# A change to a kernel

A Trainium2 kernel in Tile. Each change is traced through the code before it is run; then its result is given, and at the end why.

## The inputs

From the reference program:

~~~python
kernel_name = 'mk_macaron_d4_jaxref_r8_82cc13'
~~~

The reference program's inputs, by name, type and shape:

~~~text
L0_attn_x: float32 [2, 512, 256]
L0_attn_q_w: float32 [256, 256]
L0_attn_k_w: float32 [256, 256]
L0_attn_v_w: float32 [256, 256]
L0_attn_g_w: float32 [256, 256]
L0_attn_out_w: float32 [256, 256]
L0_attn_fc1_w: float32 [256, 1024]
L0_attn_fc1_b: float32 [1024]
L0_attn_fc2_w: float32 [1024, 256]
L0_attn_fc2_b: float32 [256]
L0_attn_retn_norm_w: float32 [256]
L0_attn_final_norm_w: float32 [256]
L0_ffn_wg_router: float32 [32, 256]
L0_ffn_w_gate: float32 [32, 256, 176]
L0_ffn_w_up: float32 [32, 256, 176]
L0_ffn_w_down: float32 [32, 176, 256]
L0_ffn_ws_gate: float32 [256, 352]
L0_ffn_ws_up: float32 [256, 352]
L0_ffn_ws_down: float32 [352, 256]
L1_attn_Wq: float32 [256, 256]
L1_attn_bq: float32 [256]
L1_attn_Wk: float32 [256, 256]
L1_attn_bk: float32 [256]
L1_attn_Wv: float32 [256, 256]
L1_attn_bv: float32 [256]
L1_attn_Wo: float32 [256, 256]
L1_attn_bo: float32 [256]
L1_attn_Wi: float32 [256, 1]
L1_attn_bi: float32 [1]
L1_ffn_weight: float32 [256, 256]
L1_ffn_bias: float32 [256]
L2_attn_W_in: float32 [256, 1288]
L2_attn_conv_w: float32 [768, 4]
L2_attn_conv_b: float32 [768]
L2_attn_dt_bias: float32 [8]
L2_attn_A_log: float32 [8]
L2_attn_D_param: float32 [8]
L2_attn_norm_w: float32 [512]
L2_attn_W_out: float32 [512, 256]
L2_ffn_wg: float32 [256, 8]
L2_ffn_W: float32 [8, 256, 256]
L2_ffn_b: float32 [8, 256]
L3_attn_in_proj_w: float32 [256, 8512]
L3_attn_conv_w: float32 [4352, 4]
L3_attn_conv_b: float32 [4352]
L3_attn_dt_bias: float32 [64]
L3_attn_A_log: float32 [64]
L3_attn_D_param: float32 [64]
L3_attn_norm_w: float32 [4096]
L3_attn_out_proj_w: float32 [4096, 256]
L3_ffn_gate_w: float32 [8, 256]
L3_ffn_w1: float32 [8, 256, 176]
L3_ffn_w2: float32 [8, 176, 256]
L3_ffn_w3: float32 [8, 256, 176]
L3_ffn_sw1: float32 [256, 176]
L3_ffn_sw2: float32 [176, 256]
L3_ffn_sw3: float32 [256, 176]
~~~

## The kernel

This version passes the check below. Parts that the changes do not touch are left out, as marked.

~~~python
from contextlib import ExitStack, contextmanager, nullcontext
from functools import partial
from itertools import groupby
import numpy as np
import concourse.bass as bass
import concourse.tile as tile
from concourse import mybir
F32 = mybir.dt.float32
AF = mybir.ActivationFunctionType
ALU = mybir.AluOpType
AX = mybir.AxisListType
I32 = mybir.dt.int32
PSUM = bass.MemoryType.PSUM
DRAM = bass.MemoryType.DRAM
P = 128
B, S, D = 2, 512, 256
T = B * S
NC = T // P
# ... lines 19 to 24 left out
def _const_array():
    p = np.arange(P)[:, None]
    f = np.arange(P)[None, :]
    parts = {
        "ident": (p == f),
        "le": np.concatenate([p <= f, np.ones((P, S - P), bool)], 1),
        "gt": (p > f),
        "lt": (p < f),
        "hm": (p // DH == np.arange(8)[None, :]),
        "desc": np.broadcast_to(8 - np.arange(8)[None, :], (P, 8)),
        "jrow": np.broadcast_to(np.arange(S)[None, :], (P, S)),
        "icol": np.arange(NC)[None, :] * P + p,
        "before": np.concatenate([np.ones((P, S - P)), p > f, np.zeros((P, S - P))], 1),
        "weight": np.where(p == P - 1, 1.0 + S - P, 1.0),
        "own": (p // 16 % 2 == np.arange(2)[None, :]),
        "own4": (p // 8 % 4 == np.arange(4)[None, :]),
    }
    at, out = 0, []
    for k, v in parts.items():
        v = np.asarray(v, np.float32)
        _CST[k] = (at, v.shape[1])
        at += v.shape[1]
        out.append(v)
    return np.ascontiguousarray(np.concatenate(out, 1))
def _retention_tables():
    angle = (1.0 / 10000.0 ** np.linspace(0.0, 1.0, DH // 2)).astype(np.float32)
    ang = (np.arange(S, dtype=np.float32)[:, None] * np.repeat(angle, 2)[None, :]).astype(np.float64)
    sin, cos = np.sin(ang), np.cos(ang)
    sign = np.where(np.arange(DH) % 2 == 0, -1.0, 1.0)
    i = np.arange(S, dtype=np.float64)[:, None]
    decay = np.log(1.0 - 2.0 ** (-5.0 - np.arange(NH, dtype=np.float64)))[None, :]
    norm = np.sqrt(np.cumsum(np.exp(i * decay), 0))
    qf = np.exp(i * decay) / norm
    kf = np.exp(-i * decay) * DH**-0.5
    tabs = []
    for base in (cos, sin * sign):
        rows = [(base[:, None, :] * g[:, :, None]).reshape(S, D) for g in (qf, kf)]
        tabs.append(np.concatenate(rows, 1))
    t = np.stack(tabs, 1).reshape(CB, P, 2, 2 * D).transpose(1, 0, 2, 3)
    return np.ascontiguousarray(t.reshape(P, -1), np.float32)
_const_array()
class Carve:
    def __init__(self, *flats):
        self.flats, self.at, self.made = flats, [0] * len(flats), {}
    def tile(self, shape, dtype, name):
        if name not in self.made:
            n = int(np.prod(shape[1:]))
            i = next(i for i, f in enumerate(self.flats) if self.at[i] + n <= f.shape[1])
            t = self.flats[i][: shape[0], self.at[i] : self.at[i] + n]
            self.at[i] += n
            if len(shape) == 3:
                t = t.rearrange("p (a b) -> p a b", b=shape[2])
            self.made[name] = t
        return self.made[name]
class Route:
    def __init__(self, net, sb, xT, xn, pre, names, E, F, K, FS, PER, tiles, cap, r, scores, scale):
        self.net, self.sb, self.xT, self.xn = net, sb, xT, xn
        self.xns = [xn[c // CB][:, c % CB, :] for c in range(NC)]
        self.E, self.K, self.cap, self.r, self.scores = E, K, cap, r, scores
        a = net.a
        net.calls += 1
        self.table = net.dram.tile([T, D + E], F32, name=f"table{net.calls}")
        self.rows = net.dram.tile([r * T, D], F32, name=f"rows{net.calls}")
        self.rv = self.rows.rearrange("(c p n) d -> c p n d", p=P, n=r)
        self.tv = self.table[:, :D].rearrange("(b c p) d -> b p c d", p=P, b=B)
        self.m = sb.tile([P, NC], F32, name="m")
        self.s = sb.tile([P, NC, E], F32, name="lg")
        self.mask = sb.tile([P, NC, E], F32, name="tk_mask")
        self.router, self.shared = a[pre + names[0]], [a[pre + n] for n in names[4:]] + [FS]
        self.turned, self.scored, self.chosen = set(), set(), set()
        self.blocks, self.scales = None, {}
    def load(self):
        self.w = self.sb.tile([self.E, D], F32, name="router")
        self.net.nc.sync.dma_start(self.w, self.router)
    def weights(self, psum):
        self.rT = self.net.router_weights(self.sb, psum, self.w, self.E)
    def clear(self):
        nc = self.net.nc
        zero = self.sb.tile([P, D], F32, name="zero")
        nc.gpsimd.memset(zero, 0.0)
        for c in range(NC):
            nc.sync.dma_start(self.rv[c, :, : self.K, :], zero.unsqueeze(1).to_broadcast([P, self.K, D]))
    def measure(self, c):
        self.scales[c] = self.net.scale(self.sb, f"r{c}", c)
    def centre(self, c):
        self.net.centre(self.xns[c], c, *self.scales.pop(c))
    def norm(self, c):
        self.measure(c)
        self.centre(c)
    def turn(self, c, psum):
        pt = psum.tile([P, KD, P], F32, tag="mm", name="pt_r")
        for k in range(KD):
            self.net.nc.tensor.transpose(pt[:, k, :], self.xns[c][:, k * P : (k + 1) * P], self.net.ident)
        self.net.nc.scalar.copy(self.xT[:, :, c * P : (c + 1) * P], pt)
    def logit(self, c, psum):
        ps = psum.tile([P, self.E], F32, tag="mm", name="ps_lg")
        for k in range(KD):
            self.net.nc.tensor.matmul(
                ps, self.xT[:, k, c * P : (c + 1) * P], self.rT[:, k, :], start=(k == 0), stop=(k == KD - 1)
            )
        self.net.nc.vector.tensor_copy(self.s[:, c, :], ps)
        self.turned.add(c // CB)
    def score(self, b):
        if b not in self.scored:
            self.scored.add(b)
            bs = slice(b * CB, (b + 1) * CB)
            self.scores(self.s[:, bs], self.m[:, bs])
    def choose(self, b):
        if b not in self.chosen:
            self.chosen.add(b)
            bs = slice(b * CB, (b + 1) * CB)
            self.net.topk(self.sb, self.mask[:, bs], self.s[:, bs], self.E, self.K, b)
    def store(self, b, engine):
        engine.dma_start(self.tv[b], self.xn[b])
class Net:
    def __init__(self, ctx, tc, a, out):
        self.ctx, self.tc, self.nc, self.a, self.out = ctx, tc, tc.nc, a, out
        self.keep = ctx.enter_context(tc.tile_pool(name="keep", bufs=1))
        self.wpool = ctx.enter_context(tc.tile_pool(name="weights", bufs=5))
        self.dram = ctx.enter_context(tc.tile_pool(name="hbm", bufs=1, space=DRAM))
        self.turn, self.calls = 0, 0
        self.route = self.late = None
        self.pending = {}
        self.ahead = None
        nc = self.nc
        self.x = self.keep.tile([P, NC, D], F32, name="x")
        for b in range(B):
            nc.sync.dma_start(
                self.x[:, b * CB : (b + 1) * CB, :], a["L0_attn_x"][b].rearrange("(c p) d -> p c d", p=P)
            )
        n = sum(v[1] for v in _CST.values())
        cst = self.keep.tile([P, n], F32, name="cst")
        at = sum(_CST[k][1] for k in ("ident", "le"))
        nc.scalar.dma_start(cst[:, :at], a["cst"][:, :at])
        nc.scalar.dma_start(cst[:, at:], a["cst"][:, at:])
# ... lines 160 to 206 left out
    def settle(self, b, n=CB, psum=None):
        parts = self.pending.get(b, [])
        while len(parts) > CB - n:
            parts.pop(0)(psum)
        if not parts:
# ... lines 212 to 271 left out
    def layernorm_T(self, es, psum):
        xT, self.turned = self.turned, None
        early = xT is not None
        if self.late:
            xT = self.lateT
        elif not early:
            xT = es.enter_context(self.tc.tile_pool(name="xT", bufs=1)).tile([P, KD, T], F32, name="xT")
        p = es.enter_context(self.tc.tile_pool(name="ln", bufs=1))
        made = {}
        def normed():
            return self.laten if self.late else p.tile([P, CB, D], F32, tag="xn", name="xn")
        def measure(b):
            made[b] = self.scales(p, b)
# ... lines 285 to 288 left out
        def row(b):
            if b == 0 and early:
# ... lines 291 to 294 left out
            measure(b)
# ... lines 296 to 317 left out
        return xT, row, measure, norm, turn
# ... lines 319 to 326 left out
    def topk(self, pool, out, s, e, k, b):
# ... lines 328 to 334 left out
        thr = m8[:, :, k - 1 : k].to_broadcast([P, CB, e])
# ... lines 336 to 341 left out
        nc.vector.tensor_tensor(cum, cum, need.unsqueeze(2).to_broadcast([P, CB, e]), ALU.is_le)
# ... lines 343 to 412 left out
    def comb_transposed(self, pool, psum, comb, groups):
        ct = pool.tile([8, groups, T], F32, name="combT")
# ... lines 415 to 423 left out
    def slots(self, sb, tp, psM, mask, e, cap, r):
# ... lines 425 to 437 left out
        nc.vector.tensor_tensor(row, row, first.unsqueeze(2).to_broadcast([P, NC, e]), ALU.add)
# ... lines 439 to 441 left out
        nc.vector.scalar_tensor_tensor(keep, pos[:, :NC, :], float(cap), mask, ALU.is_lt, ALU.mult)
# ... lines 443 to 452 left out
    def slot_lists(self, sb, tp, bank, hl, row, r, e0, hi, pad, tag=None):
        nc = self.nc
        LO, CT = 32, 32
# ... lines 456 to 502 left out
        parts = [partial(low, j) for j in range(LO)] + [partial(high, j) for j in range(hi)] + [meet]
        return {e0 + i: (get, put, i * nt) for i in range(G)}, parts
    def experts_sparse(self, ew, ps, xes, table, rows, lists, w, ex, f, tiles, beside=(), ahead=4, wp=None, done=None):
# ... lines 506 to 510 left out
        def load(e):
            t = wp.tile([P, 2 * (KD * f + D)], F32, tag="wo", name="wo") if wp else self.w("we")
            wgu = t[:, : 2 * KD * f].rearrange("p (n k f) -> p n k f", k=KD, n=2)
            wd = t[:FH, 2 * KD * f : 2 * KD * f + 2 * D].rearrange("p (q d) -> p q d", q=2)
            nc.sync.dma_start(wgu[:, 0], g[e].rearrange("(p k) f -> p k f", k=KD))
            nc.sync.dma_start(wgu[:, 1], up[e].rearrange("(p k) f -> p k f", k=KD))
            nc.sync.dma_start(wd, down[e].rearrange("(p q) d -> p q d", q=2))
            self.loaded.append(self.last_on("SP"))
            return wgu, wd
        def gather(n, e, js):
            xe = xes[n % len(xes)]
            get, _, at = lists[e]
            for i, j in enumerate(js):
                nc.gpsimd.indirect_dma_start(
# ... lines 525 to 528 left out
                    bounds_check=T - 1,
# ... lines 530 to 566 left out
        def down_(n, e, js, hT, wd):
# ... lines 568 to 573 left out
                        py[:, i, :], hT[:, q, i * P : (i + 1) * P], wd[:, q, :], start=(q == 0), stop=(q == 1)
                    )
            self.evac(y, py)
            _, put, at = lists[e]
            for i, j in enumerate(js):
                put_rows = nc.gpsimd.indirect_dma_start(
                    rows,
                    bass.IndirectOffsetOnAxis(put[:, at + j : at + j + 1], 0),
                    y[:, i, :],
                    None,
                    bounds_check=last,
                    oob_is_err=False,
                )
                for other in self.puts:
                    self.tc.declare_no_dep(put_rows.ins, other.ins, reason="no two slots have one row")
                for other in self.taken:
                    self.tc.declare_no_dep(put_rows.ins, other, reason="lower ranks than this expert can have")
                self.puts.append(put_rows)
            if done and js[-1] == tiles[-1]:
                done(e)
        units = [(e, tiles[i : i + 2]) for e in ex for i in range(0, len(tiles), 2)]
        N = len(units)
        st, held = {}, {}
        def fetch(n):
            e, js = units[n]
            if e not in held:
                held[e] = load(e)
            st[n] = [held[e], gather(n, e, js)]
        for n in range(min(ahead, N)):
            fetch(n)
        for n in range(N + 2):
            if n + ahead < N:
                fetch(n + ahead)
            if n < N and n != 1:
                st[n].append(turn_x(n, st[n][1], len(units[n][1])))
            if 0 <= n - 2 < N:
                st[n - 2].append(turn_h(n - 2, st[n - 2][3], len(units[n - 2][1])))
            if 0 <= n - 1 < N:
                (wgu, _), xe, xeT = st[n - 1][:3]
                e, js = units[n - 1]
                st[n - 1].append(hidden(n - 1, e, xe, xeT, wgu, len(js)))
            if n == 1 and n < N:
                st[n].append(turn_x(n, st[n][1], len(units[n][1])))
            if 0 <= n - 2 < N:
                down_(n - 2, *units[n - 2], st[n - 2][4], st[n - 2][0][1])
                del st[n - 2]
            for _ in range(min(4, len(beside))):
                beside.pop(0)()
    def moe(self, pre, names, E, F, K, FS, PER, tiles, cap, r, scores, scale):
        nc, tc, a = self.nc, self.tc, self.a
        _, wg, wu, wd, sg, su, sd = (a[pre + n] for n in names)
        RW = D + E
        early = K - max(1, K // 3)
        route, self.route = self.route, None
        with ExitStack() as es:
            lists = es.enter_context(tc.tile_pool(name="f0li", bufs=1))
            xes = [lists.tile([P, 2, RW], F32, name=f"xe{i}") for i in range(6)]
            for t in xes:
                nc.gpsimd.memset(t, 0.0)
            with ExitStack() as fs:
                psA = fs.enter_context(tc.tile_pool(name="f0a", bufs=2, space=PSUM))
                psM = fs.enter_context(tc.tile_pool(name="f0m", bufs=4, space=PSUM))
                psL = fs.enter_context(tc.tile_pool(name="f0l", bufs=2, space=PSUM))
                work = fs.enter_context(tc.tile_pool(name="f0w", bufs=2))
                sb = fs.enter_context(tc.tile_pool(name="f0", bufs=1))
                with tc.tile_pool(name="ln", bufs=1) as lp:
                    new = route is None
                    if new:
                        xT = sb.tile([P, KD, T], F32, name="xT")
                        xn = [lp.tile([P, CB, D], F32, name=f"xn{b}") for b in range(B)]
                        route = Route(self, sb, xT, xn, pre, names, E, F, K, FS, PER, tiles, cap, r, scores, scale)
                        route.load()
                        route.weights(psM)
                    xT, s, m, mask, table, rows = route.xT, route.s, route.m, route.mask, route.table, route.rows
                    tail = {}
                    left = [b for b in range(B) if b not in route.turned]
                    with self.in_order(tail, ("PE", "Activation")):
                        if left:
                            self.warm(psM, 4)
                        for b in left:
                            self.layernorm(lp, route.xn[b], b, *self.scales(lp, b))
                            for k in range(KD):
                                self.transpose_tokens(route.xn[b], xT, psM, b, k)
                            self.logits(s[:, b * CB : (b + 1) * CB], psM, xT, route.rT, E, b)
                        normed = self.last_on("Pool")
                        for b in range(B):
                            route.score(b)
                        for b in left:
                            route.store(b, nc.scalar)
                if cap < T and new:
                    zero = lists.tile([P, D], F32, name="zero")
                    nc.vector.memset(zero, 0.0)
                    with tc.issue_after(normed):
                        for c in range(NC):
                            nc.gpsimd.dma_start(route.rv[c, :, :K, :], zero.unsqueeze(1).to_broadcast([P, K, D]))
                    normed = self.last_on("Pool")
# ... lines 670 to 676 stand in the diff
                    lists, sb, lambda: psL.tile([P, S], F32, tag="mm", name="ps_sl"), hl, row, r, 0, HI, PAD
                )
                for f in parts:
                    f()
                nc.vector.tensor_tensor(s, s, mask, ALU.mult)
                nc.vector.tensor_reduce(m, s, AX.X, ALU.add)
                nc.vector.tensor_scalar(m, m, 1e-20, None, ALU.add)
                nc.vector.reciprocal(m, m)
                nc.vector.tensor_scalar(m, m, scale, None, ALU.mult)
                nc.vector.tensor_tensor(s, s, m.unsqueeze(2).to_broadcast([P, NC, E]), ALU.mult)
                nc.scalar.dma_start(table[:, D:].rearrange("(c p) e -> p c e", p=P), s)
                blocks = route.blocks or self.load_shared(sg, su, sd, FS)
                with tc.issue_after(tail["PE"]) if left else nullcontext():
                    for half in range(B):
                        self.shared_unit(work, psA, psM, xT, blocks, half, 0.5)
                over = lists.tile([1, 1], I32, name="over")
                nc.vector.tensor_scalar(over, full[0:1, :], float(len(tiles) * P), None, ALU.is_gt)
            ew = es.enter_context(tc.tile_pool(name="f0e", bufs=1))
            with tc.tile_pool(name="f0p", bufs=1, space=PSUM) as psE:
                self.puts, self.loaded, self.taken = [], [], []
                sums = {}
                tv = route.rows.rearrange("(c p n) d -> n p c d", p=P, n=r)
                def take(j):
                    if j == 0:
                        t = sums["of"]
                    else:
                        t = ew.tile([P, NC, D], F32, name="yr")
                    nc.sync.dma_start(t, tv[j])
                    self.taken.append(self.last_on("SP"))
                    for c in range(0, NC if j else 0, 2):
                        ac = sums["of"][:, c : c + 2, :]
                        nc.vector.tensor_tensor(ac, ac, t[:, c : c + 2, :], ALU.add)
                def done(e):
                    j = e - (E - K)
                    if j == 0:
                        sums["of"] = self.w("sums")[:, : NC * D].rearrange("p (c d) -> p c d", d=D)
                    if 0 <= j < early:
                        take(j)
                beside = []
                for e0 in range(G, E, G):
                    more, parts = self.slot_lists(
                        ew, ew, lambda: psE.tile([P, S], F32, tag="ps_ye1", name="ps_sl"), hl, row, r, e0, HI, PAD
                    )
                    where.update(more)
                    beside += parts
                args = (table, rows), ((wg, wu, wd), list(range(E)), F)
                self.experts_sparse(ew, psE, xes, *args[0], where, *args[1], tiles, beside, done=done)
            self.prepare_next([normed] * new + [self.loaded[E // 4]] * (self.calls <= 2))
            with tc.tile_pool(name="f0q", bufs=1, space=PSUM) as psE:
                some = nc.values_load(over[0:1, 0:1], min_val=0, max_val=1)
                wp = es.enter_context(tc.tile_pool(name="f0o", bufs=3))
                with tc.If(some > 0):
                    rest = list(range(len(tiles), -(-cap // P)))
                    where = {}
                    with tc.tile_pool(name="f0r", bufs=1) as rp:
                        for e0 in range(0, E, P // (4 * PER)):
                            more, parts = self.slot_lists(
                                wp,
                                rp,
                                lambda: psE.tile([P, S], F32, tag="ps_ye1", name="ps_sl"),
                                hl, row, r, e0, 4 * PER, 4 * PER, "o",
                            )
                            where.update(more)
                            for f in parts:
                                f()
                    self.taken = []
                    self.experts_sparse(ew, psE, xes, *args[0], where, *args[1], rest, ahead=0, wp=wp)
                    for j in range(early):
                        take(j)
        for c in range(0, NC, 2):
            xc = self.x[:, c : c + 2, :]
            nc.vector.tensor_tensor(xc, xc, sums["of"][:, c : c + 2, :], ALU.add)
        ys = {}
        def add_rows(b, cc, psum):
            n = K - early
            for r in range(B):
                if r not in ys and (r == b or cc == 0):
                    ys[r] = self.w("y2")[:, : CB * n * D].rearrange("p (c n d) -> p c n d", c=CB, n=n)
                    for i in range(CB):
                        nc.sync.dma_start(ys[r][:, i], route.rv[r * CB + i, :, early:K, :])
            y, xc = ys[b][:, cc], self.x[:, b * CB + cc, :]
            if psum and n > 1:
                ps = psum.tile([P, D], F32, tag="mm", name="ps_add")
                for j in range(n):
                    nc.tensor.matmul(ps, self.ident, y[:, j], start=(j == 0), stop=(j == n - 1))
                nc.vector.tensor_tensor(xc, xc, ps, ALU.add)
                return
            for j in range(n):
                nc.vector.tensor_tensor(xc, xc, y[:, j], ALU.add)
        for b in range(B):
            self.pending[b] = [partial(add_rows, b, cc) for cc in range(CB)]
    def l0_routed(self):
        nc = self.nc
        E, K = 32, 6
        def softmax(s, m):
            mb = m.unsqueeze(2).to_broadcast([P, CB, E])
            nc.vector.tensor_reduce(m, s, AX.X, ALU.max)
            nc.vector.tensor_tensor(s, s, mb, ALU.subtract)
            nc.scalar.activation(s, s, AF.Exp)
            nc.vector.tensor_reduce(m, s, AX.X, ALU.add)
# ... lines 777 to 790 stand in the diff
    def l3_ffn(self):
        self.moe(*self.l3_routed())
    @contextmanager
    def l0_weights(self):
        with self.tc.tile_pool(name="l0keep", bufs=1) as sb:
            self.tab = sb.tile([P, CB, 2, 2 * D], F32, name="tab")
            self.small = sb.tile([P, 1024], F32, name="small")
            yield
    def l0_attn_ahead(self):
        a, pre = self.a, "L0_attn_"
        w1 = self.w("w1")[:, : KD * 5 * D].rearrange("p (k n d) -> p k n d", k=KD, n=5)
        for n, name in enumerate(("q_w", "k_w", "v_w", "g_w", "out_w")):
            self.nc.sync.dma_start(w1[:, :, n, :], a[pre + name].rearrange("(k p) d -> p k d", p=P))
        nw, fw = self.col(pre + "retn_norm_w", D), self.col(pre + "final_norm_w", D)
        fb1, fb2 = self.col(pre + "fc1_b", a[pre + "fc1_w"].shape[1]), self.row(pre + "fc2_b")
        self.w1 = w1, nw, fw, fb1, fb2
        self.nc.sync.dma_start(self.tab.rearrange("p c s d -> p (c s d)"), a["tab"])
    def l0_attn(self):
        nc, tc, a = self.nc, self.tc, self.a
        pre = "L0_attn_"
        HQ = 32
        NQ = P // HQ
        NG = NH // NQ
        assert NQ == NG
        with ExitStack() as es:
            sb = es.enter_context(tc.tile_pool(name="a0", bufs=1))
            wk = es.enter_context(tc.tile_pool(name="a0w", bufs=2))
            psS = es.enter_context(tc.tile_pool(name="a0s", bufs=1, space=PSUM))
            psM = es.enter_context(tc.tile_pool(name="a0m", bufs=2, space=PSUM))
            w1, nw, fw, fb1, fb2 = self.w1
            tab = self.tab
            F = a[pre + "fc1_w"].shape[1]
            NF = F // P
            half = sb.tile([P, NH], F32, name="half")
            nc.gpsimd.memset(half, -0.5)
            h0 = sb.tile([P, NC, D], F32, name="h0")
            sc = sb.tile([P, NC, 2], F32, name="ln_sc")
            nb = sb.tile([P, NC], F32, name="ln_nb")
            mvs = {}
            def settle(c):
                if c < NC:
                    self.settle(c // CB, c % CB + 1)
            def scales(c):
                if c >= NC:
                    return
                mv = mvs[c] = self.moment(sb, c, c)
                var = mv[:, 1:2]
                nc.gpsimd.tensor_scalar(sc[:, c, 0:1], var, 1.0 + EPS, EPS * EPS, ALU.mult, ALU.add)
                nc.gpsimd.tensor_scalar(sc[:, c, 1:2], var, EPS, None, ALU.add)
                nc.gpsimd.tensor_tensor(sc[:, c, :], sc[:, c, :], half[:, :2], ALU.pow)
# ... lines 841 to 942 left out
            def scores(c):
# ... lines 944 to 951 left out
                for r in range(NQ):
                    sT = wk.tile([P, NG, P], F32, tag=f"sT{r}", name=f"sT{r}", bufs=1)
                    nc.vector.tensor_tensor(
                        sT, ps[r], self.c["le"][:, :P].unsqueeze(1).to_broadcast([P, NG, P]), ALU.mult
# ... lines 956 to 983 left out
            def gate(c):
# ... lines 985 to 1007 left out
                nc.gpsimd.tensor_tensor(od, od, ss.unsqueeze(2).to_broadcast([P, NH, DH]), ALU.mult)
# ... lines 1009 to 1060 left out
                    py = psS.tile([P, D], F32, tag=f"s{cc % 4}", name="py")
# ... lines 1062 to 1074 left out
            with self.in_order({}):
# ... lines 1076 to 1114 left out
                xT = flat[:, : KD * T].rearrange("p (k t) -> p k t", k=KD)
                xn = flat[:, KD * T : KD * T + CB * D].rearrange("p (c d) -> p c d", c=CB)
                at = KD * T + CB * D
                route = self.route = Route(self, Carve(flat[:, at:], self.small), xT, [xn, xn], *self.l0_routed())
                route.load()
                route.blocks = self.load_shared(*route.shared)
                route.clear()
# ... lines 1122 to 1180 left out
    def l1(self):
# ... lines 1182 to 1190 left out
        with ExitStack() as es:
# ... lines 1192 to 1199 left out
            xT = sbe.tile([P, KD, T], F32, name="xT")
            qT = sb.tile([P, KD, T], F32, name="qT")
# ... lines 1202 to 1230 left out
            def measure(c):
                ms[c] = self.scale(sb, f"a_{c}", c)
# ... lines 1233 to 1239 left out
            def importance(b):
# ... lines 1241 to 1249 left out
                nc.vector.tensor_tensor(
                    own,
                    ibs[b].rearrange("p (c t) -> p c t", c=CB),
                    self.ident.unsqueeze(1).to_broadcast([P, CB, P]),
# ... lines 1254 to 1345 left out
            with tc.tile_pool(name="a1m", bufs=4, space=PSUM) as psM:
                self.warm(psM, 18)
                for c in range(NC + 4):
# ... lines 1349 to 1360 left out
                    if 0 <= c - 3 < NC:
                        measure(c - 3)
                    if c >= 4:
                        norm(c - 4)
                    if c == 1:
                        nc.gpsimd.tensor_copy(wib, wi.to_broadcast([P, KD, P]))
# ... lines 1367 to 1375 left out
                for b in range(B):
                    nc.gpsimd.memset(vas[b], 0.0)
                    nc.gpsimd.tensor_copy(
                        vas[b][:, :, DH : DH + 1], self.c["weight"].unsqueeze(1).to_broadcast([P, NH, 1])
# ... lines 1380 to 1391 left out
            def scores(n):
# ... lines 1393 to 1402 left out
                nc.vector.tensor_tensor(p, half, mh.unsqueeze(3).to_broadcast([P, NQ, 2, P]), ALU.subtract)
# ... lines 1404 to 1429 left out
            def finish(c):
# ... lines 1431 to 1439 left out
                nc.vector.tensor_tensor(
                    o, p3[:, :, 0:DH], den.unsqueeze(2).to_broadcast([P, NH, DH]), ALU.mult
# ... lines 1442 to 1481 left out
                if n >= 5 and n % 2:
                    if (n - 5) // 2 < NC:
                        front((n - 5) // 2)
                    if 0 <= (n - 7) // 2 < NC:
                        turn_x((n - 7) // 2)
                if n >= 8 and n % 2 == 0 and (n - 8) // 2 < NC:
                    back((n - 8) // 2)
    @contextmanager
    def l2_weights(self):
        nc, tc, a = self.nc, self.tc, self.a
        E = 8
        pre = "L2_ffn_"
        with tc.tile_pool(name="f2keep", bufs=1) as keep:
            self.w8T = keep.tile([P, KD, E, D], F32, name="w8T")
            self.b8 = keep.tile([E, D], F32, name="b8")
            self.wg8 = keep.tile([P, KD, E], F32, name="wg8")
            self.into = keep.tile([P, KD, T], F32, name="nxT")
            nc.sync.dma_start(self.wg8, a[pre + "wg"].rearrange("(k p) e -> p k e", p=P))
            nc.sync.dma_start(self.b8, a[pre + "b"])
            with tc.tile_pool(name="f2pm", bufs=4, space=PSUM) as psM:
                for e0 in range(0, E, 4):
                    wn = self.w("w8")[:, : 4 * KD * D].rearrange("p (e c d) -> p e c d", e=4, c=KD)
                    for e in range(4):
                        nc.sync.dma_start(wn[:, e], a[pre + "W"][e0 + e].rearrange("(c p) d -> p c d", p=P))
                    for k in range(KD):
                        for e2 in range(0, 4, 2):
                            ps = psM.tile([P, 2, KD, P], F32, tag="mm", name="ps_w8")
                            for e in range(2):
                                for c in range(KD):
                                    nc.tensor.transpose(
                                        ps[:, e, c, :], wn[:, e2 + e, c, k * P : (k + 1) * P], self.ident
                                    )
                            self.evac(
                                self.w8T[:, k, e0 + e2 : e0 + e2 + 2, :].rearrange("p e d -> p (e d)"),
                                ps.rearrange("p e c d -> p (e c d)"),
                            )
            yield
    def l2_ffn(self):
        nc, tc = self.nc, self.tc
        E = 8
        with ExitStack() as es:
            sb = es.enter_context(tc.tile_pool(name="f2", bufs=3))
            st = es.enter_context(tc.tile_pool(name="f2s", bufs=1))
            psM = es.enter_context(tc.tile_pool(name="f2m", bufs=8, space=PSUM))
            ms, xts, ws, wTs, nms = {}, {}, {}, {}, {}
            into, self.into = self.into, None
            self.turned = into
            route = None
            if into is None:
                self.late = self.ctx.enter_context(tc.tile_pool(name="late", bufs=1, side="right"))
                self.lateT = self.late.tile([P, KD, T], F32, name="lateT")
                self.laten = self.late.tile([P, CB, D], F32, name="laten")
                self.latec = self.late.tile([P, 720], F32, name="latec")
                route = self.next_route()
                route.load()
            def next_measure(c):
                if into is not None and 0 <= c < CB:
                    nms[c] = self.scale(st, f"n{c}", c)
            def next_turn(c):
                if c not in nms:
                    return
                xn = self.centre(sb.tile([P, D], F32, tag="nxn", name="nxn"), c, *nms.pop(c))
                pt = psM.tile([P, KD, P], F32, tag="mm", name="pt_nx")
                for k in range(KD):
                    nc.tensor.transpose(pt[:, k, :], xn[:, k * P : (k + 1) * P], self.ident)
                nc.scalar.copy(into[:, :, c * P : (c + 1) * P], pt)
            def measure(c):
                ms[c] = self.scale(st, c, c)
            def turn(c):
                if c == NC:
                    return
                xn = self.centre(sb.tile([P, D], F32, tag="xn", name="xn"), c, *ms.pop(c))
                pt = psM.tile([P, KD, P], F32, tag="mm", name="pt")
                for k in range(KD):
                    nc.tensor.transpose(pt[:, k, :], xn[:, k * P : (k + 1) * P], self.ident)
                xts[c] = sb.tile([P, KD, P], F32, tag="xT", name="xT")
                nc.scalar.copy(xts[c], pt)
            def gates(c):
                if c == NC:
                    return
                pl = psM.tile([P, E], F32, tag="mm", name="pl")
                for k in range(KD):
                    nc.tensor.matmul(pl, xts[c][:, k, :], self.wg8[:, k, :], start=(k == 0), stop=(k == KD - 1))
                m, t, r = (st.tile([P, 1], F32, name=f"{n}{c}") for n in ("m", "t", "r"))
                lg = sb.tile([P, E], F32, tag="lg", name="lg")
                oh = sb.tile([P, E], F32, tag="oh", name="oh")
                w = ws[c] = st.tile([P, E], F32, name=f"w{c}")
                nc.vector.tensor_reduce(m, pl, AX.X, ALU.max)
                nc.vector.tensor_scalar(lg, pl, m, None, ALU.subtract)
                nc.scalar.activation(w, lg, AF.Exp)
                nc.vector.scalar_tensor_tensor(oh, lg, 0.0, self.c["desc"], ALU.is_equal, ALU.mult)
                nc.vector.tensor_reduce(t, oh, AX.X, ALU.max)
                nc.vector.tensor_scalar(oh, oh, t, 0.5, ALU.is_equal, ALU.mult)
                nc.vector.tensor_reduce(r, w, AX.X, ALU.add)
                nc.vector.reciprocal(r, r)
                nc.vector.scalar_tensor_tensor(w, w, r, oh, ALU.mult, ALU.mult)
            def experts(c, e2):
                if c < 0:
                    return
                xT, w, xc = xts[c], ws[c], self.x[:, c, :]
                ps = psM.tile([P, 2, D], F32, tag="mm", name="ps_y")
                for k in range(KD):
                    nc.tensor.matmul(
                        ps, xT[:, k, :], self.w8T[:, k, 2 * e2 : 2 * e2 + 2, :], start=(k == 0), stop=(k == KD - 1)
                    )
                for e in range(2):
                    ei = 2 * e2 + e
                    nc.vector.scalar_tensor_tensor(xc, ps[:, e, :], w[:, ei : ei + 1], xc, ALU.mult, ALU.add)
            def bias_turn(c):
                if c < 0:
                    return
                ct = psM.tile([E, P], F32, tag="mm", name="ps_ct")
                nc.tensor.transpose(ct, ws[c], self.ident)
                wTs[c] = sb.tile([E, P], F32, tag="wT", name="wT")
# ... lines 1596 to 1615 left out
            for c in range(-1, NC):
# ... lines 1617 to 1620 left out
                if n == 0:
                    measure(0)
                    measure(1)
                if n + 1 < NC and n:
                    measure(n + 1)
# ... lines 1626 to 1643 left out
    def mixer_constants(self, pre, nh, sb):
# ... lines 1645 to 1660 left out
        def turn(psum):
            nc.vector.tensor_copy(
                v[:NX, 2, :].rearrange("m (two d) -> m two d", two=2), d.unsqueeze(2).to_broadcast([NX, 2, P // 2])
# ... lines 1664 to 1676 left out
    def mamba(self, pre, win, wout, nh):
# ... lines 1678 to 1687 left out
        with ExitStack() as es:
            psM = es.enter_context(tc.tile_pool(name=pre + "m", bufs=3, space=PSUM))
            xT, row, measure, norm, turn = self.layernorm_T(es, psM)
# ... lines 1691 to 1709 left out
            def decay_sums(b):
# ... lines 1711 to 1722 left out
                nc.vector.tensor_tensor(t1, pd, prm[:, 0, :].unsqueeze(1).to_broadcast(sh), ALU.add)
# ... lines 1724 to 1735 left out
                nc.vector.scalar_tensor_tensor(
                    da, d, -1.0, nA.unsqueeze(1).to_broadcast(sh), ALU.mult, ALU.mult
# ... lines 1738 to 1784 left out
            CT = sb.tile([P, T], F32, name="CT")
# ... lines 1786 to 1792 left out
            def products(b):
# ... lines 1794 to 1804 left out
                nc.vector.tensor_tensor(
                    m, pm, self.c["le"][:, :P].unsqueeze(1).to_broadcast([P, CB, P]), ALU.mult
                )
                nc.scalar.copy(M, m)
            def bp(t):
                return t.unsqueeze(2).to_broadcast([P, HG, HP])
# ... lines 1811 to 1874 left out
            def masked(k):
                nc.vector.tensor_tensor(
                    k["lm"], k["lm"], M[:, k["cc"], :].unsqueeze(1).to_broadcast([P, HG, P]), ALU.mult
                )
            def from_start(k):
                if k["cc"] > 0:
                    ct = CT[:, k["c"] * P : (k["c"] + 1) * P].unsqueeze(1).to_broadcast([P, HG, P])
# ... lines 1882 to 1904 left out
                py = k["py"] = psA.tile([P, NM, P], F32, name="py")
# ... lines 1906 to 1991 left out
            def both(parts):
                for p in parts:
# ... lines 1994 to 1996 left out
            with self.in_order(tail, ("PE", "Activation", "DVE")):
# ... lines 1998 to 2010 left out
                if few:
                    measure(1)
                b_taps()
                next(d0)
                next(d0)
                if few:
                    norm(1)
                c_taps()
                next(d0)
                x[0][0]()
                if few:
                    turn(1, 0)
                    turn(1, 1)
                else:
                    self.settle(1)
                x.append(prep_front(us[0], 1))
                next(d0)
                next(d0)
                next(d0, None)
                x[1][0]()
                for i in range(3):
                    chunk(i)
                b_silu()
                c_silu()
                products(0)
                x[0][1]()
                x[1][1]()
                x.append(prep_front(us[0], 2))
                prep_back(us[0], 0)
                x[2][0]()
                x[2][1]()
                prep_back(us[0], 1)
                x.append(prep_front(us[0], 3))
                exponents(ks[0])
                x[3][0]()
                x[3][1]()
                prep_back(us[0], 2)
                exponents(ks[1])
                if few:
                    next(d1)
                raised(ks[0])
                if few:
                    next(d1)
                    next(d1)
                back = (us[0], NM - 1)
                if few:
                    later = {0: [d1.__next__, d1.__next__, d1.__next__], 1: [d1.__next__, lambda: next(d1, None)]}
                else:
                    parts = [lambda: measure(1), None, lambda: norm(1), lambda: turn(1, 0), lambda: turn(1, 1)]
                    parts += [d1.__next__] * 7 + [lambda: next(d1, None)]
                    later = {i: [f] for i, f in enumerate(parts) if f}
            if not few:
                route = self.next_route()
                first = NS - 7
                parts = [lambda: (route.load(), route.measure(0), route.measure(1))]
                parts += [lambda: (route.measure(2), route.measure(3), route.centre(0))]
                parts += [lambda: (route.weights(psM), route.centre(1), route.centre(2))]
                parts += [lambda: (route.centre(3), route.turn(0, psM), route.turn(1, psM))]
                parts += [lambda: (route.store(0, nc.sync), route.turn(2, psM), route.turn(3, psM), route.logit(0, psM))]
                parts += [lambda: (route.logit(1, psM), route.logit(2, psM)), lambda: route.logit(3, psM)]
                later.update({first + i: [f] for i, f in enumerate(parts)})
            convs = ((0, 0), (0, 1)) if few else ((NG - 4, CB - 1), (NG - 3, CB - 1))
            for s in range(NS):
                n, cc = steps[s]
                nxt = n + 1 < len(order)
                last = order[n] == (0, NG - 1)
                k, ahead = ks[s], s + 2 < NS
                with self.in_order(tail):
                    if s > 0:
                        squares(ks[s - 1])
                    if cc == 0 and n + 2 < len(order):
                        fetch_wx(*order[n + 2])
                    if cc == 2 and n + 2 < len(order):
                        fetch_wt(*order[n + 2])
                    chunk(s + 3)
                    if cc % 2 and ahead:
                        exponents(ks[s + 2])
                    elif cc % 2 == 0:
                        masked(k)
                    rest = None
                    if nxt:
                        taps, rest = prep_front(unit(n + 1), cc)
                        taps()
                    if back:
                        prep_back(*back)
                        back = None
                    z_gate(k)
                    to_end(k)
                    if rest:
                        rest()
                        back = (us[n + 1], cc)
                    if cc % 2 and ahead:
                        raised(ks[s + 1])
                    elif cc % 2 == 0:
                        masked(ks[s + 1])
                    if s + 1 < NS:
                        from_start(ks[s + 1])
                    main(k)
                    gate(k)
                    both(later.get(s, ()))
                    if cc % 2 == 0 and ahead:
                        exponents(ks[s + 2])
                    if s > 0:
                        all_squares(ks[s - 1])
                        project(ks.pop(s - 1))
                if s > 0 and n and cc == 0 and order[n][1] == 0:
                    add_row(order[n - 1][0])
                with self.in_order(tail):
# ... lines 2119 to 2146 left out
def macaron_kernel(tc, a, out, stages=STAGES):
    with ExitStack() as ctx:
# ... lines 2149 to 2153 left out
        for layer, parts in groupby(stages, lambda s: s[:2]):
            with getattr(net, layer + "_weights", nullcontext)():
                for s in parts:
# ... lines 2157 to 2178 left out
~~~

## The check

Each version is built for the chip and then run in the instruction-level simulator with its race detector on. The run must end, and the outputs must be finite and agree with the reference within bounds. A version can fail by a data race, a semaphore race, a deadlock, NaN or inf, wrong values, a read of memory that it has not written, or a refusal by the build. The simulator fills memory that was never written with NaN and refuses most reads of bytes that still belong to an earlier tile. Tile gives a tile its slot at its first write; tiles of one tag take their slots in the order in which the code first writes them, while other ready work may be reordered; a deadlock over slots is found when the kernel is built.

## Change 1, to the kernel above

~~~diff
--- before.py
+++ after.py
@@ -670,7 +670,7 @@
                 for b in range(B):
                     route.choose(b)
                 hl, row, full = self.slots(lists, sb, psL, mask, E, cap, r)
-                HI = len(tiles) * 4
+                HI = (len(tiles) + 1) * 4
                 PAD = 1 << (HI - 1).bit_length()
                 G = P // PAD
                 where, parts = self.slot_lists(
@@ -777,14 +777,14 @@
             nc.vector.reciprocal(m, m)
             nc.vector.tensor_tensor(s, s, mb, ALU.mult)
         names = ("wg_router", "w_gate", "w_up", "w_down", "ws_gate", "ws_up", "ws_down")
-        return "L0_ffn_", names, E, 176, K, 352, 4, [0, 1], 2 * (T * K // E), 8, softmax, 0.5
+        return "L0_ffn_", names, E, 176, K, 352, 4, [0], 2 * (T * K // E), 8, softmax, 0.5
     def l0_ffn(self):
         self.moe(*self.l0_routed())
     def l3_routed(self):
         def sigmoid(s, m):
             self.nc.scalar.activation(s, s, AF.Sigmoid)
         names = ("gate_w", "w1", "w3", "w2", "sw1", "sw3", "sw2")
-        return "L3_ffn_", names, 8, 176, 2, 176, 8, [0, 1, 2], T, 2, sigmoid, 0.5 * 2.5
+        return "L3_ffn_", names, 8, 176, 2, 176, 8, [0, 1], T, 2, sigmoid, 0.5 * 2.5
     def next_route(self):
         route = self.route = Route(self, Carve(self.latec), self.lateT, [self.laten] * 2, *self.l3_routed())
         return route
~~~

### Trace

1. Hunks in diff order.
 - Hunk 1: `HI = (len(tiles) + 1) * 4`. It feeds `PAD`, `G` and the main slot lists.
 - Hunk 2: L0 static `tiles` goes from `[0, 1]` to `[0]`. It touches units, gathers, puts, the `over` threshold and `rest`.
 - Hunk 3: L3 `tiles` goes from `[0, 1, 2]` to `[0, 1]`, with the same dependents.

2. Hunk 1 numbers. L0: HI = (1+1)*4 = 8, formerly 2*4 = 8, so PAD 8 and G 16. L3: HI = (2+1)*4 = 12, formerly 12, so PAD 16 and G 8. List shapes and `at` strides do not move. L0 and L3 lists now hold one tile more than the static pass consumes. Space is unchanged.

3. Do the side parts still finish before L0 expert 16? There are 32 low + 8 high + 1 meet = 41 parts, taken four per trip. Trips 0 to 11 pop up to 48. `fetch(16)` comes at n = 12, ahead of that trip's pops, and finds the list made. L3 has `range(8, 8, 8)`, hence no side parts. Closed.

4. Main pass units. L0 gives one unit `(e, [0])` per expert, N = 32. L3 gives `(e, [0, 1])`, N = 8, formerly 16. With `ahead=4`, trip n = 0 of L3 loads expert 4, the fifth load, and trip 1 loads expert 5, which needs expert 0's slot. Expert 0's `down_` comes at n = 2 and needs only loads already issued, so no cycle shows in the printed lines. L0 had this one-unit pattern with 32 units. `self.loaded[E // 4]` is index 8 or 2, both present. `js[-1] == tiles[-1]` holds for 0 == 0 and 1 == 1, so `done` fires.

5. Overflow branch. L0 places 1024*6 = 6144 choices over 32 experts, mean 192. If `full` is the largest count, it exceeds 128 and `some` is 1. `rest` is `range(1, 3)`, giving slots 128 to 383, with cap 384. L3 has 2048 choices over 8 experts, mean 256 against the threshold 256. Any imbalance takes the branch, and `rest` is 2 to 7, up to slot 1023. Static and rest tiles together cover the range once. The bodies of `slots` and `slot_lists` are left out.

6. Branch pipeline, `ahead=0`: trip 0 fetches unit 0, trip 2 fetches unit 2 while units 0 and 1 live, and `f0o` has three buffers for `wo`. At the end, n = N and N+1 only drain. L3 has units [2,3], [4,5], [6,7], three per expert as before ([3,4], [5,6], [7]). `self.taken = []` restores ordering of the new puts behind the earlier row reads. Disjoint slots support the declared independence among puts. No race is shown.

7. Are partial rows read before the branch fills them? `done(e)` at e = E-K+j calls `take(j)` in the static pass, executing `nc.sync.dma_start(t, tv[j])` over all tokens. For L0, early = 6-2 = 4, so ranks 0 to 3 are read at experts 26 to 29. Rows of slots 128 and up are then missing. L0's `route.clear()` inside `l0_attn` writes zeros over `:K`; on a new route the `cap < T and new` block does so. L0 reads zeros, and the branch later repeats the takes: j = 0 overwrites `sums["of"]`, then 1 to 3 add. L0 closes finite.

8. The same question for L3: early = 2-1 = 1, so `take(0)` fires at expert 6 and copies every rank-0 row of a fresh `rows` tile. Who wrote them? Clearing in `moe` requires `cap < T`, but L3 passes cap = T = 1024. `next_route` only constructs; the printed mamba parts call load, measure, weights, centre, turn, store and logit, and `l2_ffn` calls load. No printed line there calls `clear`. Only the puts write `rows`, and statically they now reach slots 0 to 255.

9. Concrete trip: if an expert among 0 to 6 has 300 tokens, 44 are deferred. For expert 0 every token is rank 0; for later ones, those without a lower-numbered choice are. Their rank-0 rows are unwritten when expert 6 finishes. The static limit used to be 384, half as much again as the mean; now it equals the mean. Only perfect balance, or excess confined to other ranks, avoids this.

10. Does the second `take(0)` rescue it? It overwrites `sums["of"]` after the rest pass, and `range(0, 0, 2)` makes no sum with j = 0, so the final output can be finite. The first DMA has nevertheless already read the NaN fill of never-written DRAM. That is NaN on the way, earlier than the repair. The rank-1 rows are read by `add_rows` after the branch and are complete.

11. Weighing: list geometry, pipeline and branch ordering close on printed lines. The L3 static `take(0)` over uncleared, partly filled rows is nearly certain with real routing counts and independent of schedule. The forecast is a stop on NaN at that copy. Some doubt remains whether a copied and later overwritten NaN is reported, or is named an unwritten read.

Verdict before the run: it produces NaN or inf (chance of passing: 27 in 100).

### Result

The version produced NaN or inf.

~~~text
NonfiniteError: rows3_11621 has 33024 nan elements, 12.59765625%
~~~

## Trying a fix

Steps 8 to 10 found it: 33024 is 129 rows of D = 256, and 12.59765625% of the 262144 elements in `tv[0]`; those rank-0 rows of `rows3_11621` await the branch. The repair must zero `rows` wherever `cap == T`; `xes[-1]`, already zeroed, supplies zeros without space.

~~~diff
--- before.py
+++ after.py
@@ -661,4 +661,7 @@
                         for b in left:
                             route.store(b, nc.scalar)
+                if cap == T:
+                    for c in range(NC):
+                        nc.sync.dma_start(route.rv[c, :, :K, :], xes[-1][:, 0, :D].unsqueeze(1).to_broadcast([P, K, D]))
                 if cap < T and new:
                     zero = lists.tile([P, D], F32, name="zero")
~~~

With K = r = 2 the eight copies write every row before any put, so the early `take(0)` reads zeros and the branch's take replaces them. Tile must order the copies after the memset of `xes[-1]`, before its first gather and before the puts. No tile or slot is added. The remaining risks are a missing order between copies and the puts, whose mutual order is waived, and L3's branch, which now runs with three units per expert. Chance of passing: 77 in 100.

The patched version passed the check.

The run confirms that zeroing the rows ends the stop; it proves no single copy needed, and the patched version was not run on a chip. The patch only quiets the check: the early `take(0)` still reads incomplete rows and its result is still discarded. "must zero `rows`" asks too much: `early` = 1, so `:early` in place of `:K` covers the read. The puts, each of which scatters into the whole of `rows`, and the first gather into `xes[-1]` now wait for the copies.

## Why change 1 failed

The deciding rule comes from the message and the stated check: a DMA copy's read of the NaN fill as float32 stops the run, even when its result is overwritten later. In the passing kernel three tiles covered 384 slots, enough for this input's rank-0 rows.

A missing rank-0 row implies an overflow, so the branch (if `full` is the largest count, its lines being left out) repeats `take(0)` before `sums["of"]` is used. By the code a chip would only copy stale bytes and discard them (not run).

The trace in hindsight. The forecast was right, and steps 7 to 10 decided it: the early rank-0 read, the missing clear for cap = T, and the later overwrite. Step 9's doubt about routing balance is settled: the input does defer rank-0 rows. Step 11's doubt is settled too: a NaN that is overwritten later is still reported, as nonfinite elements. Step 5 rested on an assumption about `full`, whose computation is left out, and step 4 on printed lines alone for the absence of a cycle; the patched version passed with both unchanged. Step 8 inferred from the printed late-path calls that nothing clears the rows; the pass once copies of zeros are added agrees.

To carry over. When a change moves scattered rows from an unconditional pass into a later conditional one, check each read placed between the two, and check for every configuration whether all that it reads has been written by then, by a clear or by the earlier pass, even if that read's result is overwritten afterwards.
